# Pairing the one-hot lookup evacuations on ScalarE, and reordering the middle tiles' layer steps with one ReLU issued inside a gram step

A Trainium2 kernel in raw Bass, reviewed for correctness before it was run.

## The reference

~~~python
import numpy as np
import jax
import jax.numpy as jnp
def _softmax(x, axis=-1):
    return jax.nn.softmax(x, axis=axis)
def _gelu(x):
    return jax.nn.gelu(x, approximate=True)
def _silu(x):
    return jax.nn.silu(x)
def _sigmoid(x):
    return jax.nn.sigmoid(x)
def _layernorm(x, axis=-1, eps=1e-05):
    m = jnp.mean(x, axis=axis, keepdims=True)
    v = jnp.var(x, axis=axis, keepdims=True)
    return (x - m) / jnp.sqrt(v + eps)
def _scatter_add(tgt, idx, src, axis=0):
    return tgt.at[idx].add(src)
def _segment_sum(src, seg, n):
    return jax.ops.segment_sum(src, seg, n)
kernel_name = 'mk_dlrm_tower_d1_rec_r8_766735'
def setup_inputs(seed: int=0):
    np.random.seed(seed)
    _w = jnp.asarray
    def _rec_inputs():
        import jax
        import jax.numpy as jnp
        _tk = jax.random.key(seed)
        ids = jnp.stack([jax.random.randint(jax.random.fold_in(_tk, 200 + f), (512,), 0, v, jnp.int32) for f, v in enumerate([12500, 125000, 1250, 12500, 1000, 1000, 1000, 12500, 12500, 1250, 12500, 1250, 1000, 1250, 1250, 1250, 1000, 12500, 1250, 12500, 12500, 1250, 1250, 1000, 1250, 1250])], axis=1)
        tbl_0 = 0.05 * jax.random.normal(jax.random.fold_in(_tk, 500 + 0), (12500, 128), jnp.float32)
        tbl_1 = 0.05 * jax.random.normal(jax.random.fold_in(_tk, 500 + 1), (125000, 128), jnp.float32)
        tbl_2 = 0.05 * jax.random.normal(jax.random.fold_in(_tk, 500 + 2), (1250, 128), jnp.float32)
        tbl_3 = 0.05 * jax.random.normal(jax.random.fold_in(_tk, 500 + 3), (12500, 128), jnp.float32)
        tbl_4 = 0.05 * jax.random.normal(jax.random.fold_in(_tk, 500 + 4), (1000, 128), jnp.float32)
        tbl_5 = 0.05 * jax.random.normal(jax.random.fold_in(_tk, 500 + 5), (1000, 128), jnp.float32)
        tbl_6 = 0.05 * jax.random.normal(jax.random.fold_in(_tk, 500 + 6), (1000, 128), jnp.float32)
        tbl_7 = 0.05 * jax.random.normal(jax.random.fold_in(_tk, 500 + 7), (12500, 128), jnp.float32)
        tbl_8 = 0.05 * jax.random.normal(jax.random.fold_in(_tk, 500 + 8), (12500, 128), jnp.float32)
        tbl_9 = 0.05 * jax.random.normal(jax.random.fold_in(_tk, 500 + 9), (1250, 128), jnp.float32)
        tbl_10 = 0.05 * jax.random.normal(jax.random.fold_in(_tk, 500 + 10), (12500, 128), jnp.float32)
        tbl_11 = 0.05 * jax.random.normal(jax.random.fold_in(_tk, 500 + 11), (1250, 128), jnp.float32)
        tbl_12 = 0.05 * jax.random.normal(jax.random.fold_in(_tk, 500 + 12), (1000, 128), jnp.float32)
        tbl_13 = 0.05 * jax.random.normal(jax.random.fold_in(_tk, 500 + 13), (1250, 128), jnp.float32)
        tbl_14 = 0.05 * jax.random.normal(jax.random.fold_in(_tk, 500 + 14), (1250, 128), jnp.float32)
        tbl_15 = 0.05 * jax.random.normal(jax.random.fold_in(_tk, 500 + 15), (1250, 128), jnp.float32)
        tbl_16 = 0.05 * jax.random.normal(jax.random.fold_in(_tk, 500 + 16), (1000, 128), jnp.float32)
        tbl_17 = 0.05 * jax.random.normal(jax.random.fold_in(_tk, 500 + 17), (12500, 128), jnp.float32)
        tbl_18 = 0.05 * jax.random.normal(jax.random.fold_in(_tk, 500 + 18), (1250, 128), jnp.float32)
        tbl_19 = 0.05 * jax.random.normal(jax.random.fold_in(_tk, 500 + 19), (12500, 128), jnp.float32)
        tbl_20 = 0.05 * jax.random.normal(jax.random.fold_in(_tk, 500 + 20), (12500, 128), jnp.float32)
        tbl_21 = 0.05 * jax.random.normal(jax.random.fold_in(_tk, 500 + 21), (1250, 128), jnp.float32)
        tbl_22 = 0.05 * jax.random.normal(jax.random.fold_in(_tk, 500 + 22), (1250, 128), jnp.float32)
        tbl_23 = 0.05 * jax.random.normal(jax.random.fold_in(_tk, 500 + 23), (1000, 128), jnp.float32)
        tbl_24 = 0.05 * jax.random.normal(jax.random.fold_in(_tk, 500 + 24), (1250, 128), jnp.float32)
        tbl_25 = 0.05 * jax.random.normal(jax.random.fold_in(_tk, 500 + 25), (1250, 128), jnp.float32)
        _rk = jax.random.fold_in(_tk, 7)
        r_dense = -0.000520686 + 1.00062 * jax.random.normal(jax.random.fold_in(_rk, 101), (512, 128), jnp.float32)
        W_top1 = 0.0456912 * jax.random.normal(jax.random.fold_in(_tk, 801), (479, 512), jnp.float32)
        W_top2 = 0.0441942 * jax.random.normal(jax.random.fold_in(_tk, 802), (512, 256), jnp.float32)
        W_top3 = 0.0625 * jax.random.normal(jax.random.fold_in(_tk, 803), (256, 1), jnp.float32)
        b_top1 = jnp.zeros((512,), jnp.float32)
        b_top2 = jnp.zeros((256,), jnp.float32)
        return (r_dense, ids, tbl_0, tbl_1, tbl_2, tbl_3, tbl_4, tbl_5, tbl_6, tbl_7, tbl_8, tbl_9, tbl_10, tbl_11, tbl_12, tbl_13, tbl_14, tbl_15, tbl_16, tbl_17, tbl_18, tbl_19, tbl_20, tbl_21, tbl_22, tbl_23, tbl_24, tbl_25, W_top1, b_top1, W_top2, b_top2, W_top3)
    r_dense, ids, tbl_0, tbl_1, tbl_2, tbl_3, tbl_4, tbl_5, tbl_6, tbl_7, tbl_8, tbl_9, tbl_10, tbl_11, tbl_12, tbl_13, tbl_14, tbl_15, tbl_16, tbl_17, tbl_18, tbl_19, tbl_20, tbl_21, tbl_22, tbl_23, tbl_24, tbl_25, W_top1, b_top1, W_top2, b_top2, W_top3 = _rec_inputs()
    def _L0_rec_setup():
        import jax, jax.numpy as jnp
        import numpy as np
        B, NUM_EMBS, D = (2048, 26, 128)
        key = jax.random.key(seed)
        k1, k2 = jax.random.split(key)
        dense = jax.random.normal(k1, (B, D), dtype=jnp.float32)
        embs = jax.random.normal(k2, (B, NUM_EMBS, D), dtype=jnp.float32)
        return {'dense': dense, 'embs': embs}
    _L0_rec_all = _L0_rec_setup()
    _L0_rec_in = {k: v for k, v in _L0_rec_all.items() if k in ()}
    del _L0_rec_all
    return {'r_dense': r_dense, 'ids': ids, 'tbl_0': tbl_0, 'tbl_1': tbl_1, 'tbl_2': tbl_2, 'tbl_3': tbl_3, 'tbl_4': tbl_4, 'tbl_5': tbl_5, 'tbl_6': tbl_6, 'tbl_7': tbl_7, 'tbl_8': tbl_8, 'tbl_9': tbl_9, 'tbl_10': tbl_10, 'tbl_11': tbl_11, 'tbl_12': tbl_12, 'tbl_13': tbl_13, 'tbl_14': tbl_14, 'tbl_15': tbl_15, 'tbl_16': tbl_16, 'tbl_17': tbl_17, 'tbl_18': tbl_18, 'tbl_19': tbl_19, 'tbl_20': tbl_20, 'tbl_21': tbl_21, 'tbl_22': tbl_22, 'tbl_23': tbl_23, 'tbl_24': tbl_24, 'tbl_25': tbl_25, 'W_top1': W_top1, 'b_top1': b_top1, 'W_top2': W_top2, 'b_top2': b_top2, 'W_top3': W_top3}
def reference(r_dense, ids, tbl_0, tbl_1, tbl_2, tbl_3, tbl_4, tbl_5, tbl_6, tbl_7, tbl_8, tbl_9, tbl_10, tbl_11, tbl_12, tbl_13, tbl_14, tbl_15, tbl_16, tbl_17, tbl_18, tbl_19, tbl_20, tbl_21, tbl_22, tbl_23, tbl_24, tbl_25, W_top1, b_top1, W_top2, b_top2, W_top3):
    import jax
    import jax.numpy as jnp
    def _L0_rec_ref(dense, embs):
        import jax, jax.numpy as jnp
        import numpy as np
        B, NUM_EMBS, D = (2048, 26, 128)
        T = jnp.concatenate([dense[:, None, :], embs], axis=1)
        N = T.shape[1]
        Z = jnp.einsum('bnd,bmd->bnm', T, T)
        iu0, iu1 = jnp.triu_indices(N, k=1)
        return Z[:, iu0, iu1]
    e = jnp.stack([tbl_0[ids[:, 0]], tbl_1[ids[:, 1]], tbl_2[ids[:, 2]], tbl_3[ids[:, 3]], tbl_4[ids[:, 4]], tbl_5[ids[:, 5]], tbl_6[ids[:, 6]], tbl_7[ids[:, 7]], tbl_8[ids[:, 8]], tbl_9[ids[:, 9]], tbl_10[ids[:, 10]], tbl_11[ids[:, 11]], tbl_12[ids[:, 12]], tbl_13[ids[:, 13]], tbl_14[ids[:, 14]], tbl_15[ids[:, 15]], tbl_16[ids[:, 16]], tbl_17[ids[:, 17]], tbl_18[ids[:, 18]], tbl_19[ids[:, 19]], tbl_20[ids[:, 20]], tbl_21[ids[:, 21]], tbl_22[ids[:, 22]], tbl_23[ids[:, 23]], tbl_24[ids[:, 24]], tbl_25[ids[:, 25]]], axis=1)
    z = _L0_rec_ref(r_dense, e)
    z = z.reshape(z.shape[0], -1)
    h = jnp.concatenate([z, r_dense], axis=1)
    h = jnp.maximum(h @ W_top1 + b_top1, 0.0)
    h = jnp.maximum(h @ W_top2 + b_top2, 0.0)
    y = h @ W_top3
    return y
_drawn_inputs = setup_inputs
def setup_inputs(seed=0):
    import zlib
    import numpy as np
    out = dict(_drawn_inputs(seed))
    spreads = {'b_top1': (0.0, 0.1), 'b_top2': (0.0, 0.1)}
    factors = {}
    for name, (base, spread) in spreads.items():
        noise = np.random.default_rng([zlib.crc32(name.encode()), seed]).standard_normal(out[name].shape)
        drawn = base * np.exp(spread * noise) if base else spread * noise
        out[name] = jnp.asarray(drawn.astype(out[name].dtype))
    for name, factor in factors.items():
        out[name] = (out[name] * factor).astype(out[name].dtype)
    return out
~~~

## The kernel before

This version passed the check below.

~~~python
from contextlib import ExitStack
import concourse.bass as bass
from concourse import mybir
P = 128
BATCH = 512
TILES = BATCH // P
D = 128
SIZES = [12500, 125000, 1250, 12500, 1000, 1000, 1000, 12500, 12500, 1250, 12500, 1250, 1000, 1250, 1250, 1250, 1000,
         12500, 1250, 12500, 12500, 1250, 1250, 1000, 1250, 1250]
FIELDS = len(SIZES)
PLACES = FIELDS + 1
PAD = 32
SAMPLES = 4
H1 = 512
H2 = 256
ONEHOT = [4, 5, 6, 12, 16, 23, 2, 9, 11, 13, 14, 15]
K_OH = len(ONEHOT)
OH_ROWS = P
OH_CHUNKS = [-(-SIZES[f] // OH_ROWS) for f in ONEHOT]
KINDS = sorted(set(OH_CHUNKS))
MOST = max(OH_CHUNKS)
TABLES = 5
VECTOR_ROWS = [(2, 2), (2, 3), (3, 0), (3, 2)]
IDS = 5
HEADED = 2
HEAD = 3
PARTS = 3
HOTS = 8
GROUP = 4
CHUNKS_PER_ROW = 3
CHUNKS_BEHIND = 14
GATHER_AFTER = {37: ("gram", 1), 38: ("burst", 2), 40: ("gram", 2), 41: ("burst", 3), 42: ("gram", 3),
                43: ("burst", 4), 44: ("gram", 4), 48: ("burst", 5), 50: ("gram", 5), 52: ("burst", 6), 53: ("gram", 6)}
ACT_EVERY = 5
DENSE_AFTER = 5
COPIED_AFTER = 8
ROWS_AFTER = {4: [(0, 0)], 5: [(0, 1)], 6: [(0, 2)], 7: [(0, 3)], 8: [(1, 0)], 9: [(1, 1)]}
GATHERED = [f for f in range(FIELDS) if f not in ONEHOT]
PLACE_FIELDS = ONEHOT + GATHERED
FIRST = 1 + K_OH
ROW_TILES = TILES
LOOKUP_BANKS = 6
GROUPS = [(a, min(4, PLACES - a)) for a in range(FIRST, PLACES, 4)]
CHUNKS = 3
QUADS = P // PAD
LOW = FIELDS - QUADS * CHUNKS
SMALL = LOW - QUADS * CHUNKS
HIGH_ROWS = [LOW + CHUNKS * (g + 1) for g in range(QUADS)]
LOW_ROWS = [LOW - CHUNKS * g for g in range(QUADS)]
LOW_AT = [PAD - n for n in LOW_ROWS]
SMALL_AT = [PAD * (QUADS - SMALL + n) + HIGH_ROWS[QUADS - SMALL + n] for n in range(SMALL)]
MOVES = QUADS + SMALL
SCALAR_MOVES = 2
SHARED_MOVES = 3
PIECES = H2 // P
BLOCKS = H1 // P
BIAS_AT = PAD + HIGH_ROWS[1]
HALVES = 2
COUPLE = 2
COUPLED = PAD + FIELDS
GRAM_BANKS = 4
BANK = 512
QH = P // SAMPLES // HALVES
ACT_SAMPLES = 2
WARM_UP = 19
LOW_PARTS = {(i, OH_CHUNKS[i] // 2 + 1): (i + 1, 0, OH_CHUNKS[i + 1]) for i in range(1, K_OH - 1)}
LOW_PARTS.update({(0, 0): (0, 0, HEAD), (0, 4): (0, HEAD, OH_CHUNKS[0]), (0, 5): (1, 0, HEAD),
                  (1, 1): (1, HEAD, OH_CHUNKS[1])})
def timeline():
    steps = []
    for i in range(K_OH):
        steps.append(("onehot", 0, i))
        steps += [("rows", t, g) for t, g in ROWS_AFTER.get(i, [])]
    steps += [("rows", 1, 2), ("burst", 0, 0), ("rows", 1, 3), ("gram", 0, 0), ("rows", 2, 0), ("burst", 0, 1),
              ("dense", 0, 0), ("gram", 0, 1), ("burst", 1, 0), ("rows", 2, 1), ("gram", 1, 0), ("burst", 1, 1),
              ("gram", 1, 1), ("layer1", 0, 0), ("rows", 2, 2), ("layer1", 0, 1), ("rows", 2, 3), ("layer2", 0, 0),
              ("burst", 2, 0), ("gram", 2, 0), ("dense", 1, 0), ("burst", 2, 1), ("layer1", 1, 0), ("gram", 2, 1),
              ("layer1", 1, 1), ("rows", 3, 0), ("rows", 3, 1), ("dense", 2, 0), ("rows", 3, 2), ("layer1", 2, 0),
              ("rows", 3, 3), ("layer1", 2, 1), ("burst", 3, 0), ("gram", 3, 0), ("burst", 3, 1), ("gram", 3, 1),
              ("layer2", 1, 0), ("layer2", 2, 0), ("dense", 3, 0), ("layer1", 3, 0), ("layer2", 3, 0), ("turn", 0, 0),
              ("layer3", 3, 0)]
    return steps
STEPS = timeline()
def banks_filled(step):
    return sum(kind == "rows" for kind, _, _ in STEPS[:STEPS.index(step) + 1])
def rows_copied(n, vector):
    made = [(t, g) for kind, t, g in STEPS if kind == "rows"][:n]
    return sum((step in VECTOR_ROWS) == vector for step in made)
def first_hot(i):
    return sum(OH_CHUNKS[:i])
def ends_group(k):
    return k % GROUP == GROUP - 1 or k + 1 in [first_hot(i + 1) for i in range(K_OH)]
def groups_used(n):
    return sum(ends_group(k) for k in range(n - 1)) + 1
def chunks_first(j):
    return min(j * CHUNKS_PER_ROW - CHUNKS_BEHIND, first_hot(K_OH))
def split_parts(i, c):
    return i + min(i, HEADED) + (1 if i >= HEADED or c < HEAD else 2)
def by_both(t, u):
    return t == TILES - 1 and u % 2 == 1
def units_ready(t, u):
    if by_both(t, u):
        return u // 2 + 1
    return t + 1 + (u // 2 if t == TILES - 1 else 0)
def by_scalar(k):
    return k % ACT_EVERY == ACT_EVERY - 1
def hots_made(k, scalar):
    return sum(by_scalar(x) == scalar for x in range(k + 1))
def dlrm_tower(nc, dense, ids, ids_oh, tbls, small, w1, w2, tail, ends, out):
    f32, f32r, i32 = mybir.dt.float32, mybir.dt.float32r, mybir.dt.int32
    ALU, ACT = mybir.AluOpType, mybir.ActivationFunctionType
    with ExitStack() as ctx:
        def sb(name, shape, dt=f32):
            return ctx.enter_context(nc.sbuf_tensor(name, shape, dt))
        def pb(name, shape):
            return ctx.enter_context(nc.psum_tensor(name, shape, f32))
        def sem(name):
            return ctx.enter_context(nc.semaphore(name))
        idx = sb("idx", [P, TILES, len(GATHERED)], i32)
        dense_t = sb("dense_t", [D, BATCH])
        rows = sb("rows", [P, ROW_TILES, len(GATHERED), D])
        XT = sb("XT", [P, BATCH, PAD])
        Zt = sb("Zt", [P, TILES, CHUNKS, P])
        w1_sb = sb("w1_sb", [P, CHUNKS + 1, H1])
        w2_sb = sb("w2_sb", [P, BLOCKS, H2])
        tail_sb = sb("tail_sb", [P, 2, PIECES])
        ident = sb("ident", [P, P])
        h2 = sb("h2", [P, PIECES, P])
        ends_sb = sb("ends_sb", [P, 2, H2])
        h2_sum_sb = sb("h2_sum_sb", [P, H2])
        y_column = sb("y_column", [P, TILES - 1])
        y = sb("y", [1, P])
        y_rows = sb("y_rows", [TILES - 1, P])
        ids_bc = sb("ids_bc", [OH_ROWS, IDS, BATCH], i32)
        rownum_i = sb("rownum_i", [OH_ROWS, len(KINDS), MOST], i32)
        rownum = sb("rownum", [OH_ROWS, len(KINDS), MOST])
        minus_row = sb("minus_row", [OH_ROWS, len(KINDS), MOST])
        table = sb("table", [OH_ROWS, TABLES, MOST * D])
        t_hi = sb("t_hi", [OH_ROWS, PARTS, MOST * D], f32r)
        t_lo = sb("t_lo", [OH_ROWS, PARTS, MOST * D], f32r)
        hot = sb("hot", [OH_ROWS, HOTS, BATCH], f32r)
        apart = sb("apart", [OH_ROWS, 2, BATCH])
        Zlow = table.rearrange("p t w -> p (t w)")[0:LOW, 0:2 * LOW * P].rearrange("p (t n b) -> p t n b", t=2, n=LOW)
        h1 = apart.rearrange("p t (u b) -> p t u b", b=P)
        tp = pb("tp", [P, 2, BATCH])
        work = pb("work", [P, LOOKUP_BANKS, BANK])
        gr = work[:, 0:GRAM_BANKS, :].rearrange("p (h k) (q n) -> p h (k q) n", h=HALVES, n=COUPLE * PAD)
        l2 = work[:, GRAM_BANKS, :]
        l1 = work[:, GRAM_BANKS + 1, :].rearrange("p (u b) -> p u b", b=P)
        idx_in, dense_in, w1_in, w2_in = sem("idx_in"), sem("dense_in"), sem("w1_in"), sem("w2_in")
        ids_in = [sem(f"ids_in{i}") for i in range(K_OH)]
        tail_in = [sem(f"tail_in{i}") for i in range(HEADED)]
        table_in = [sem(f"table_in{i}") for i in range(K_OH)]
        rows_in = [[sem(f"rows_in{t}_{g}") for g in range(len(GROUPS))] for t in range(TILES)]
        low_in = [sem(f"low_in{t}") for t in range(TILES)]
        tail_in_last, ends_in = sem("tail_in_last"), sem("ends_in")
        low_in_pool, y_out = sem("low_in_pool"), sem("y_out")
        ident_zero, ident_ready, xt_ready, zt_ready = (
            sem("ident_zero"), sem("ident_ready"), sem("xt_ready"), sem("zt_ready"))
        iota_ready, rownum_ready = sem("iota_ready"), sem("rownum_ready")
        hi_ready, lo_ready, apart_ready = sem("hi_ready"), sem("lo_ready"), sem("apart_ready")
        hot_dve, hot_act, hot_used = sem("hot_dve"), sem("hot_act"), sem("hot_used")
        lookup_copied, last_copied, dense_copied = sem("lookup_copied"), sem("last_copied"), sem("dense_copied")
        tp_full, tp_act, tp_dve = sem("tp_full"), sem("tp_act"), sem("tp_dve")
        gram_full, gram_dve, gram_act = sem("gram_full"), sem("gram_dve"), sem("gram_act")
        burst_done = sem("burst_done")
        low_dve, low_act = sem("low_dve"), sem("low_act")
        l1_part, l1_full, h1_ready, l2_full = sem("l1_part"), sem("l1_full"), sem("h1_ready"), sem("l2_full")
        h1_act, h2_act = sem("h1_act"), sem("h2_act")
        h2_sum, h2_ready, l3_full, y_ready = sem("h2_sum"), sem("h2_ready"), sem("l3_full"), sem("y_ready")
        turn_full, rows_ready, last_ready = sem("turn_full"), sem("rows_ready"), sem("last_ready")
        def lookup_bank(i):
            return work[:, i % LOOKUP_BANKS, :]
        def l1_block(t, u):
            if t < TILES - 1:
                return l1[:, u, :]
            if u < COUPLE:
                return tp[:, u, 0:P]
            return work[:, u - COUPLE, 0:P]
        def l2_block(t, v):
            if t < TILES - 1:
                return l2[:, 0:H2] if t < TILES - 2 else work[:, GRAM_BANKS + 1, 0:H2]
            return work[:, GRAM_BANKS - 1 - v, 0:P]
        l3 = tp[0:1, 0, P:2 * P]
        y_turned = tp[0:TILES - 1, 1, P:2 * P]
        block = ctx.enter_context(nc.Block())
        def low_stars(queue, t, quadrants, moved):
            queue.wait_ge(low_dve, HALVES * (t + 1))
            queue.wait_ge(low_act, HALVES * (t + 1))
            queue.wait_ge(zt_ready, 1)
            for g in quadrants:
                n = LOW_ROWS[g]
                queue.dma_start(Zt[PAD * g + LOW_AT[g]:PAD * (g + 1), t, :, :].rearrange("n c b -> n (c b)"),
                                Zlow[0:n, t % 2, n - CHUNKS:n, :].rearrange("n c b -> n (c b)")).then_inc(moved, 16)
        @block.sync
        def _(sp):
            def table_ids(i):
                if i >= IDS:
                    sp.wait_ge(hot_used, groups_used(first_hot(i - IDS + 1)))
                sp.dma_start(ids_bc[:, i % IDS, :],
                             ids_oh[i, :, :]).then_inc(ids_in[i], 16)
            sp.dma_start(idx[:], ids.rearrange("p (t f) -> p t f", t=TILES)).then_inc(idx_in, 16)
            table_ids(0)
            for i in range(K_OH):
                n = OH_CHUNKS[i]
                if i >= TABLES:
                    sp.wait_ge(lo_ready, split_parts(i - TABLES, MOST))
                for part, (c0, c1) in enumerate([(0, HEAD), (HEAD, n)] if i < HEADED else [(0, n)]):
                    if i == 0 and part == 0:
                        continue
                    sp.dma_start(table[:, i % TABLES, c0 * D:c1 * D],
                                 small[i][:, c0 * D:c1 * D]).then_inc(table_in[i] if part == 0 else tail_in[i], 16)
                if i > 0:
                    table_ids(i)
                if i == DENSE_AFTER:
                    sp.dma_start(dense_t[:], dense).then_inc(dense_in, 16)
            sp.dma_start(w1_sb[:], w1).then_inc(w1_in, 16)
            sp.dma_start(w2_sb[:], w2.rearrange("(j p) k -> p j k", p=P)).then_inc(w2_in, 16)
            sp.dma_start(tail_sb[:], tail).then_inc(tail_in_last, 16)
            sp.dma_start(ends_sb[:], ends.broadcast_to((P, 2 * H2)).rearrange("p (e k) -> p e k", e=2)).then_inc(ends_in, 16)
            for t in range(TILES):
                low_stars(sp, t, range(QUADS - (SHARED_MOVES if t == TILES - 1 else SCALAR_MOVES)), low_in[t])
                for n, at in enumerate(SMALL_AT):
                    sp.dma_start(Zt[at:at + 1, t, n:SMALL, :],
                                 Zlow[n:n + 1, t % 2, n:SMALL, :]).then_inc(low_in[t], 16)
            sp.wait_ge(rows_ready, 1)
            sp.dma_start(out[0:(TILES - 1) * P, :].rearrange("(t p) o -> t (p o)", t=TILES - 1), y_rows[:]).then_inc(y_out, 16)
            sp.wait_ge(last_ready, 1)
            sp.dma_start(out[(TILES - 1) * P:BATCH, :].rearrange("p o -> o p"), y[:]).then_inc(y_out, 16)
            sp.wait_ge(y_out, 16 * 2)
        @block.gpsimd
        def _(pool):
            nc.gpsimd.memset(ident[:], 0.0).then_inc(ident_zero, 1)
            for v, n in enumerate(KINDS):
                nc.gpsimd.iota(rownum_i[:, v, :], pattern=[[1, MOST]], base=0,
                               channel_multiplier=n).then_inc(iota_ready, 1)
            pool.wait_ge(ident_zero, 1)
            nc.gpsimd.affine_select(out=ident[:], in_=ident[:], compare_op=ALU.not_equal, fill=1.0, base=0,
                                    pattern=[[-1, P]], channel_multiplier=1).then_inc(ident_ready, 1)
            nc.gpsimd.memset(Zt[:], 1.0).then_inc(zt_ready, 1)
            def row_turn(j):
                if 0 < chunks_first(j) and chunks_first(j - 1) < first_hot(K_OH):
                    pool.wait_ge(hot_used, groups_used(chunks_first(j)))
                if j in GATHER_AFTER:
                    kind, n = GATHER_AFTER[j]
                    if kind == "burst":
                        pool.wait_ge(burst_done, n)
                    else:
                        pool.wait_ge(gram_full, n)
            pool.wait_ge(idx_in, 16)
            for t in range(TILES):
                for g, (a, n) in enumerate(GROUPS):
                    for place in range(a, a + n):
                        f = PLACE_FIELDS[place - 1]
                        row_turn(t * len(GATHERED) + place - FIRST)
                        nc.gpsimd.indirect_dma_start(
                            rows[:, t, place - FIRST, :], None, tbls[f],
                            bass.IndirectOffsetOnAxis(ap=idx[:, t, place - FIRST:place - FIRST + 1], axis=0)).then_inc(rows_in[t][g], 16)
            low_stars(nc.gpsimd, TILES - 1, range(QUADS - SHARED_MOVES, QUADS), low_in_pool)
        @block.tensor
        def _(pe):
            banks, halves = 0, 0
            def from_dense(t, u):
                nc.tensor.matmul(l1_block(t, u), w1_sb[:, CHUNKS, u * P:(u + 1) * P], dense_t[:, t * P:(t + 1) * P],
                                 start=t == TILES - 1 or u == 0, stop=False)
            def from_pairs(t, u):
                for c in range(CHUNKS):
                    last = nc.tensor.matmul(l1_block(t, u), w1_sb[:, c, u * P:(u + 1) * P],
                                            Zt[:, t, c, :], start=False,
                                            stop=c == CHUNKS - 1 and (t == TILES - 1 or u == BLOCKS - 1))
                return last
            def couples(t, i, half, first, end):
                for q in range(first, end):
                    for s in range(0, SAMPLES, COUPLE):
                        b = t * P + (i * SAMPLES + s) * QH + COUPLE * q
                        last = nc.tensor.matmul(gr[PAD * s:PAD * s + COUPLED, half, q, 0:COUPLE * FIELDS],
                                                XT[:, b:b + COUPLE, :].rearrange("d s n -> d (s n)")[:, 0:COUPLED],
                                                XT[:, b:b + COUPLE, 1:PLACES], start=True, stop=True)
                return last
            def rows_moved(n):
                if rows_copied(n, False):
                    pe.wait_ge(tp_act, rows_copied(n, False))
                if rows_copied(n, True):
                    pe.wait_ge(tp_dve, rows_copied(n, True))
            pe.wait_ge(ident_ready, 1)
            for _ in range(WARM_UP):
                nc.tensor.transpose(l1[:, 0, :], ident[:], ident[:])
            for kind, t, i in STEPS:
                tile = slice(t * P, (t + 1) * P)
                bank = banks % 2
                if kind == "rows":
                    if banks >= 2:
                        rows_moved(banks - 1)
                    banks += 1
                if kind == "rows":
                    a, n = GROUPS[i]
                    pe.wait_ge(rows_in[t][i], 16 * n)
                    for j in range(n):
                        last = nc.tensor.transpose(tp[:, bank, j * P:(j + 1) * P],
                                                   rows[:, t, a + j - FIRST, :], ident[:])
                    last.then_inc(tp_full, 1)
                elif kind == "onehot":
                    n = OH_CHUNKS[i]
                    if i >= LOOKUP_BANKS:
                        pe.wait_ge(lookup_copied, i - LOOKUP_BANKS + 1)
                    bank = lookup_bank(i)
                    for c in range(n):
                        k = first_hot(i) + c
                        if c == 0 or (i < HEADED and c == HEAD):
                            pe.wait_ge(hi_ready, split_parts(i, c))
                            pe.wait_ge(lo_ready, split_parts(i, c))
                        pe.wait_ge(hot_act if by_scalar(k) else hot_dve, hots_made(k, by_scalar(k)))
                        nc.tensor.matmul(bank, t_hi[:, i % PARTS, c * D:(c + 1) * D], hot[:, k % HOTS, :],
                                         start=c == 0, stop=False)
                        last = nc.tensor.matmul(bank, t_lo[:, i % PARTS, c * D:(c + 1) * D],
                                                hot[:, k % HOTS, :], start=False, stop=c == n - 1)
                        if ends_group(k):
                            last.then_inc(hot_used, 1)
                elif kind == "burst":
                    rows_moved(banks_filled(("rows", t, len(GROUPS) - 1)))
                    if halves == 0:
                        pe.wait_ge(lookup_copied, K_OH - 1)
                        pe.wait_ge(last_copied, 1)
                        pe.wait_ge(dense_copied, 1)
                        pe.wait_ge(xt_ready, 1)
                    if halves >= HALVES:
                        pe.wait_ge(gram_dve, halves - HALVES + 1)
                        pe.wait_ge(gram_act, halves - HALVES + 1)
                    couples(t, i, halves % HALVES, 0, QH // 2).then_inc(burst_done, 1)
                elif kind == "gram":
                    couples(t, i, halves % HALVES, QH // 2, QH).then_inc(gram_full, 1)
                    halves += 1
                elif kind == "dense":
                    if t == 0:
                        pe.wait_ge(lookup_copied, K_OH)
                        pe.wait_ge(w1_in, 16)
                        pe.wait_ge(dense_in, 16)
                    elif t < TILES - 1:
                        pe.wait_ge(h1_ready, t)
                    else:
                        pe.wait_ge(gram_dve, HALVES * TILES - 1)
                        pe.wait_ge(gram_act, HALVES * TILES - 1)
                        rows_moved(banks)
                    for u in range(BLOCKS):
                        from_dense(t, u)
                elif kind == "layer1" and t == TILES - 1:
                    pe.wait_ge(gram_dve, HALVES * TILES)
                    pe.wait_ge(gram_act, HALVES * TILES)
                    pe.wait_ge(low_in[t], 16 * (MOVES - SHARED_MOVES))
                    pe.wait_ge(low_in_pool, 16 * SHARED_MOVES)
                    for u in range(BLOCKS):
                        from_pairs(t, u).then_inc(l1_full, 1)
                elif kind == "layer1":
                    if i == 0:
                        pe.wait_ge(gram_dve, HALVES * (t + 1))
                        pe.wait_ge(gram_act, HALVES * (t + 1))
                        pe.wait_ge(low_in[t], 16 * MOVES)
                    for u in range(i * BLOCKS // 2, (i + 1) * BLOCKS // 2):
                        last = from_pairs(t, u)
                    last.then_inc(l1_part, 1)
                elif kind == "layer2" and t < TILES - 1:
                    if t == 0:
                        pe.wait_ge(w2_in, 16)
                    elif t == 1:
                        pe.wait_ge(y_ready, 1)
                    pe.wait_ge(h1_ready, t + 1)
                    for u in range(BLOCKS):
                        last = nc.tensor.matmul(l2_block(t, 0), h1[:, t % 2, u, :], w2_sb[:, u, :], start=u == 0,
                                                stop=u == BLOCKS - 1)
                    last.then_inc(l2_full, 1)
                elif kind == "layer2":
                    for v in range(PIECES):
                        for u in range(BLOCKS):
                            if by_both(t, u):
                                pe.wait_ge(h1_act, units_ready(t, u))
                            else:
                                pe.wait_ge(h1_ready, units_ready(t, u))
                            last = nc.tensor.matmul(l2_block(t, v), w2_sb[:, u, v * P:(v + 1) * P],
                                                    h1[:, t % 2, u, :], start=u == 0, stop=u == BLOCKS - 1)
                        last.then_inc(l2_full, 1)
                elif kind == "layer3":
                    for v in range(PIECES):
                        if v == 0:
                            pe.wait_ge(h2_ready, 1)
                        else:
                            pe.wait_ge(h2_act, 1)
                        last = nc.tensor.matmul(l3, tail_sb[:, 1, v:v + 1], h2[:, v, :], start=v == 0,
                                                stop=v == PIECES - 1)
                    last.then_inc(l3_full, 1)
                elif kind == "turn":
                    pe.wait_ge(y_ready, TILES - 1)
                    nc.tensor.transpose(y_turned, y_column[:], ident[:]).then_inc(turn_full, 1)
        def column(s):
            return s % COUPLE * FIELDS
        def copy_low(copy, t, h, half, s):
            first = h * SAMPLES * QH + s // COUPLE * COUPLE * QH + s % COUPLE
            end = first + COUPLE * QH - 1
            return copy(Zlow[:, t % 2, :, first:end:COUPLE],
                        gr[PAD * s:PAD * s + LOW, half, :, column(s):column(s) + LOW].rearrange("n q m -> n m q"))
        def copy_high(copy, t, h, half, s):
            first = h * SAMPLES * QH + s // COUPLE * COUPLE * QH + s % COUPLE
            end = first + COUPLE * QH - 1
            for g, n in enumerate(HIGH_ROWS):
                last = copy(Zt[PAD * g:PAD * g + n, t, :, first:end:COUPLE],
                            gr[PAD * s:PAD * s + n, half, :, column(s) + n - CHUNKS:column(s) + n].rearrange("n q c -> n c q"))
            return last
        def copy_rows(copy, t, g):
            a, n = GROUPS[g]
            bank = (banks_filled(("rows", t, g)) - 1) % 2
            return copy(XT[:, t * P:(t + 1) * P, a:a + n],
                        tp[:, bank, 0:n * P].rearrange("p (n b) -> p b n", n=n))
        @block.scalar
        def _(act):
            halves = 0
            def high_part(i, c0, c1):
                act.wait_ge(tail_in[i] if i < HEADED and c0 else table_in[i], 16)
                if i >= PARTS:
                    act.wait_ge(hot_used, groups_used(first_hot(i - PARTS + 1)))
                nc.scalar.copy(t_hi[:, i % PARTS, c0 * D:c1 * D],
                               table[:, i % TABLES, c0 * D:c1 * D]).then_inc(hi_ready, 1)
            mine = [k for k in range(first_hot(K_OH)) if by_scalar(k)]
            table_of = [i for i in range(K_OH) for _ in range(OH_CHUNKS[i])]
            def mine_in(i):
                return [k for k in mine if table_of[k] == i]
            def distance(j):
                i = table_of[mine[j]]
                act.wait_ge(ids_in[i], 16)
                act.wait_ge(rownum_ready, 2)
                if j >= 2:
                    act.wait_ge(hot_act, j - 1)
                c = mine[j] - first_hot(i)
                nc.scalar.activation(apart[:, j % 2, :], ids_bc[:, i % IDS, :], ACT.Abs,
                                     bias=minus_row[:, KINDS.index(OH_CHUNKS[i]), c:c + 1]).then_inc(apart_ready, 1)
            def one_hot(k):
                j = mine.index(k)
                act.wait_ge(apart_ready, j + 1)
                if k >= HOTS:
                    act.wait_ge(hot_used, groups_used(k - HOTS + 1))
                nc.scalar.activation(hot[:, k % HOTS, :], apart[:, j % 2, :], ACT.Relu, bias=1.0,
                                     scale=-1.0).then_inc(hot_act, 1)
                if 0 < j < len(mine) - 1:
                    distance(j + 1)
            def copy_lookups(i):
                act.wait_ge(hot_used, groups_used(first_hot(i + 1)))
                if i == K_OH - 1:
                    nc.scalar.copy(XT[:, 0:P, 1 + i], lookup_bank(i)[:, 0:P]).then_inc(last_copied, 1)
                    nc.scalar.copy(XT[:, P:BATCH, 1 + i], lookup_bank(i)[:, P:BATCH]).then_inc(lookup_copied, 1)
                else:
                    nc.scalar.copy(XT[:, :, 1 + i], lookup_bank(i)).then_inc(lookup_copied, 1)
            nc.scalar.dma_start(table[:, 0, 0:HEAD * D], small[0][:, 0:HEAD * D]).then_inc(table_in[0], 16)
            high_part(0, 0, HEAD)
            distance(0)
            high_part(0, HEAD, OH_CHUNKS[0])
            one_hot(mine_in(0)[0])
            high_part(1, 0, HEAD)
            distance(1)
            high_part(1, HEAD, OH_CHUNKS[1])
            for kind, t, i in STEPS:
                if kind == "onehot":
                    rest = mine_in(i)[1:]
                    if rest and i < HEADED:
                        one_hot(rest[0])
                    if i < HEADED:
                        one_hot(mine_in(i + 1)[0])
                    if i + 2 < K_OH:
                        high_part(i + 2, 0, OH_CHUNKS[i + 2])
                    if rest and i >= HEADED:
                        one_hot(rest[0])
                    if i:
                        copy_lookups(i - 1)
                    for k in rest[1:]:
                        one_hot(k)
                    if HEADED <= i < K_OH - 1:
                        one_hot(mine_in(i + 1)[0])
                    if i == K_OH - 1:
                        copy_lookups(i)
                elif kind == "gram":
                    if halves == 0:
                        act.wait_ge(zt_ready, 1)
                    if i == 0 and t >= 2:
                        act.wait_ge(low_in[t - 2], 16 * MOVES)
                    act.wait_ge(gram_full, halves + 1)
                    first, second = range(SAMPLES - ACT_SAMPLES, SAMPLES)
                    copy_low(nc.scalar.copy, t, i, halves % HALVES, first)
                    copy_low(nc.scalar.copy, t, i, halves % HALVES, second).then_inc(low_act, 1)
                    if t == TILES - 1 and i == 1:
                        copy_high(nc.scalar.copy, t, 0, (halves - 1) % HALVES, second).then_inc(gram_act, 1)
                    copy_high(nc.scalar.copy, t, i, halves % HALVES, first)
                    if t < TILES - 1 or i == 1:
                        copy_high(nc.scalar.copy, t, i, halves % HALVES, second).then_inc(gram_act, 1)
                    if t < TILES - 1 and i == 1:
                        low_stars(nc.scalar, t, range(QUADS - SCALAR_MOVES, QUADS), low_in[t])
                    halves += 1
                elif kind == "rows" and (t, i) not in VECTOR_ROWS:
                    act.wait_ge(tp_full, banks_filled((kind, t, i)))
                    copy_rows(nc.scalar.copy, t, i).then_inc(tp_act, 1)
                elif kind == "layer1" and t == TILES - 1:
                    act.wait_ge(l2_full, t - 1)
                    for u in range(1, BLOCKS, 2):
                        act.wait_ge(l1_full, 1 + u)
                        nc.scalar.activation(h1[:, t % 2, u, :], l1_block(t, u), ACT.Relu).then_inc(h1_act, 1)
                elif kind == "layer2" and t == TILES - 1:
                    act.wait_ge(tail_in_last, 16)
                    act.wait_ge(l2_full, t + PIECES)
                    nc.scalar.activation(h2[:, 1, :], l2_block(t, 1), ACT.Relu,
                                         bias=tail_sb[:, 0, 1:2]).then_inc(h2_act, 1)
        @block.vector
        def _(dve):
            halves = 0
            nc.vector.memset(XT[:, :, PLACES:PAD], 0.0).then_inc(xt_ready, 1)
            dve.wait_ge(iota_ready, len(KINDS))
            nc.vector.tensor_copy(rownum[:], rownum_i[:]).then_inc(rownum_ready, 1)
            nc.vector.tensor_scalar(minus_row[:], rownum_i[:], -1.0, None, ALU.mult).then_inc(rownum_ready, 1)
            dve.wait_ge(rownum_ready, 2)
            def low_part(i, c0, c1):
                dve.wait_ge(hi_ready, split_parts(i, c0))
                if i >= PARTS:
                    dve.wait_ge(hot_used, groups_used(first_hot(i - PARTS + 1)))
                nc.vector.tensor_tensor(t_lo[:, i % PARTS, c0 * D:c1 * D], table[:, i % TABLES, c0 * D:c1 * D],
                                        t_hi[:, i % PARTS, c0 * D:c1 * D].bitcast(f32),
                                        ALU.subtract).then_inc(lo_ready, 1)
            def end_tile(t):
                if t == 0:
                    dve.wait_ge(ends_in, 16)
                else:
                    dve.wait_ge(y_ready, t)
                dve.wait_ge(l2_full, t + 1)
                nc.vector.tensor_tensor(h2_sum_sb[:], l2_block(t, 0), ends_sb[:, 0, :], ALU.add).then_inc(h2_sum, 1)
                dve.wait_ge(h2_sum, t + 1)
                nc.vector.scalar_tensor_tensor(out=h2_sum_sb[:], in0=h2_sum_sb[:], scalar=0.0, in1=ends_sb[:, 1, :],
                                               op0=ALU.max, op1=ALU.mult,
                                               accum_out=y_column[:, t:t + 1]).then_inc(y_ready, 1)
            low_part(*LOW_PARTS[0, 0])
            for kind, t, i in STEPS:
                if kind == "onehot":
                    dve.wait_ge(ids_in[i], 16)
                    for c in range(OH_CHUNKS[i]):
                        if (i, c) in LOW_PARTS and i + c:
                            low_part(*LOW_PARTS[i, c])
                        k = first_hot(i) + c
                        if not by_scalar(k):
                            if k >= HOTS:
                                dve.wait_ge(hot_used, groups_used(k - HOTS + 1))
                            v = KINDS.index(OH_CHUNKS[i])
                            nc.vector.tensor_scalar(hot[:, k % HOTS, :], ids_bc[:, i % IDS, :],
                                                    rownum[:, v, c:c + 1], None,
                                                    ALU.is_equal).then_inc(hot_dve, 1)
                    if i == COPIED_AFTER:
                        dve.wait_ge(dense_in, 16)
                        nc.vector.tensor_copy(XT[:, :, 0], dense_t[:]).then_inc(dense_copied, 1)
                elif kind == "rows" and (t, i) in VECTOR_ROWS:
                    dve.wait_ge(tp_full, banks_filled((kind, t, i)))
                    copy_rows(nc.vector.tensor_copy, t, i).then_inc(tp_dve, 1)
                elif kind == "gram":
                    if halves == 0:
                        dve.wait_ge(zt_ready, 1)
                    if i == 0 and t >= 2:
                        dve.wait_ge(low_in[t - 2], 16 * MOVES)
                    dve.wait_ge(gram_full, halves + 1)
                    first, second = range(SAMPLES - ACT_SAMPLES)
                    copy_low(nc.vector.tensor_copy, t, i, halves % HALVES, first)
                    copy_low(nc.vector.tensor_copy, t, i, halves % HALVES, second).then_inc(low_dve, 1)
                    if t == TILES - 1 and i == 1:
                        copy_high(nc.vector.tensor_copy, t, 0, (halves - 1) % HALVES, second).then_inc(gram_dve, 1)
                    copy_high(nc.vector.tensor_copy, t, i, halves % HALVES, first)
                    if t < TILES - 1 or i == 1:
                        copy_high(nc.vector.tensor_copy, t, i, halves % HALVES, second).then_inc(gram_dve, 1)
                    halves += 1
                elif kind == "layer1" and i == (1 if t < TILES - 1 else 0):
                    if t >= 2:
                        dve.wait_ge(l2_full, t - 1)
                    if t < TILES - 1:
                        dve.wait_ge(l1_part, 2 * (t + 1))
                        nc.vector.tensor_scalar(h1[:, t % 2, :, :], l1[:], 0.0, None, ALU.max).then_inc(h1_ready, 1)
                    else:
                        for u in range(0, BLOCKS, 2):
                            dve.wait_ge(l1_full, 1 + u)
                            nc.vector.tensor_scalar(h1[:, t % 2, u, :], l1_block(t, u), 0.0, None,
                                                    ALU.max).then_inc(h1_ready, 1)
                            if u == 0:
                                end_tile(TILES - 2)
                elif kind == "layer2" and t < TILES - 2:
                    end_tile(t)
                elif kind == "layer2" and t == TILES - 1:
                    dve.wait_ge(tail_in_last, 16)
                    dve.wait_ge(l2_full, t + 1)
                    nc.vector.tensor_scalar(h2[:, 0, :], l2_block(t, 0), tail_sb[:, 0, 0:1], 0.0,
                                            ALU.add, ALU.max).then_inc(h2_ready, 1)
                elif kind == "layer3":
                    dve.wait_ge(l3_full, 1)
                    nc.vector.tensor_copy(y[:], l3).then_inc(last_ready, 1)
                elif kind == "turn":
                    dve.wait_ge(turn_full, 1)
                    nc.vector.tensor_copy(y_rows[:], y_turned).then_inc(rows_ready, 1)
def kernel(**inputs):
    import numpy as np
    import concourse.bacc as bacc
    from concourse import mybir as mb
    from concourse.bass_utils import run_bass_kernel_spmd as run
    nc = bacc.Bacc("TRN2", target_bir_lowering=False, num_devices=1)
    place_of = {0: 0, **{f + 1: 1 + i for i, f in enumerate(PLACE_FIELDS)}}
    top1 = np.asarray(inputs["W_top1"])
    w1 = np.zeros((P, CHUNKS + 1, H1), top1.dtype)
    pairs = [sorted((place_of[n], place_of[m])) for n in range(PLACES) for m in range(n + 1, PLACES)]
    for row, (n, m) in enumerate(pairs):
        if m > LOW:
            g, c = divmod(m - LOW - 1, CHUNKS)
            w1[PAD * g + n, c] = top1[row]
        elif m > SMALL:
            g, c = divmod(m - SMALL - 1, CHUNKS)
            g = QUADS - 1 - g
            w1[PAD * g + LOW_AT[g] + n, c] = top1[row]
        else:
            w1[SMALL_AT[n], m - 1] = top1[row]
    w1[BIAS_AT, CHUNKS - 1] = np.asarray(inputs["b_top1"])
    w1[:, CHUNKS] = top1[len(pairs):]
    ids = np.asarray(inputs["ids"])
    arrays = {"dense": np.asarray(inputs["r_dense"]).T, "ids": ids[:, GATHERED].reshape(TILES, P, -1).transpose(1, 0, 2).reshape(P, -1), "ids_oh": np.broadcast_to(ids[:, ONEHOT].T[:, None, :], (K_OH, OH_ROWS, BATCH)), "w1": w1, "w2": inputs["W_top2"],
              "tail": np.stack([np.asarray(inputs["b_top2"]).reshape(PIECES, P).T,
                                np.asarray(inputs["W_top3"]).reshape(PIECES, P).T], axis=1),
              "ends": np.concatenate([np.asarray(inputs["b_top2"]).reshape(1, H2),
                                      np.asarray(inputs["W_top3"]).reshape(1, H2)], axis=1)}
    arrays.update({f"tbl_{f}": inputs[f"tbl_{f}"] for f in GATHERED})
    for i, f in enumerate(ONEHOT):
        padded = np.zeros((OH_ROWS * OH_CHUNKS[i], D), np.asarray(inputs[f"tbl_{f}"]).dtype)
        padded[:SIZES[f]] = np.asarray(inputs[f"tbl_{f}"])
        arrays[f"small_{i}"] = padded.reshape(OH_ROWS, OH_CHUNKS[i] * D)
    arrays = {n: np.ascontiguousarray(a) for n, a in arrays.items()}
    aps = {n: nc.dram_tensor(n, a.shape, mb.dt.from_np(a.dtype), kind="ExternalInput").ap() for n, a in arrays.items()}
    out = nc.dram_tensor("y_out_dram", (BATCH, 1), mb.dt.float32, kind="ExternalOutput").ap()
    dlrm_tower(nc, aps["dense"], aps["ids"], aps["ids_oh"], {f: aps[f"tbl_{f}"] for f in GATHERED},
               [aps[f"small_{i}"] for i in range(K_OH)], aps["w1"], aps["w2"], aps["tail"], aps["ends"], out)
    r = run(nc, [arrays], core_ids=[0])
    return r.results[0]["y_out_dram"]
~~~

## The change

The one-hot lookup results are now taken out of PSUM two banks at a time, so ScalarE pays the fixed cost of a copy seven times instead of thirteen and writes two adjacent columns of `XT` per copy. The waits on `lookup_copied` are recounted in pairs. The timeline moves `layer2` of tile 1 ahead of tile 3's bursts and shifts some `rows` steps. Tile 1's first-layer ReLU now runs on VectorE between the low and high copies of gram (2, 1), so that the next dense step can start sooner.

~~~diff
--- before.py
+++ after.py
@@ -31,16 +31,18 @@
 CHUNKS_BEHIND = 14
 GATHER_AFTER = {37: ("gram", 1), 38: ("burst", 2), 40: ("gram", 2), 41: ("burst", 3), 42: ("gram", 3),
                 43: ("burst", 4), 44: ("gram", 4), 48: ("burst", 5), 50: ("gram", 5), 52: ("burst", 6), 53: ("gram", 6)}
 ACT_EVERY = 5
+RELU_INSIDE = (2, 1)
 DENSE_AFTER = 5
 COPIED_AFTER = 8
 ROWS_AFTER = {4: [(0, 0)], 5: [(0, 1)], 6: [(0, 2)], 7: [(0, 3)], 8: [(1, 0)], 9: [(1, 1)]}
 GATHERED = [f for f in range(FIELDS) if f not in ONEHOT]
 PLACE_FIELDS = ONEHOT + GATHERED
 FIRST = 1 + K_OH
 ROW_TILES = TILES
 LOOKUP_BANKS = 6
+PAIR = 2
 GROUPS = [(a, min(4, PLACES - a)) for a in range(FIRST, PLACES, 4)]
 CHUNKS = 3
 QUADS = P // PAD
 LOW = FIELDS - QUADS * CHUNKS
@@ -72,13 +74,13 @@
         steps.append(("onehot", 0, i))
         steps += [("rows", t, g) for t, g in ROWS_AFTER.get(i, [])]
     steps += [("rows", 1, 2), ("burst", 0, 0), ("rows", 1, 3), ("gram", 0, 0), ("rows", 2, 0), ("burst", 0, 1),
               ("dense", 0, 0), ("gram", 0, 1), ("burst", 1, 0), ("rows", 2, 1), ("gram", 1, 0), ("burst", 1, 1),
-              ("gram", 1, 1), ("layer1", 0, 0), ("rows", 2, 2), ("layer1", 0, 1), ("rows", 2, 3), ("layer2", 0, 0),
+              ("gram", 1, 1), ("layer1", 0, 0), ("layer1", 0, 1), ("rows", 2, 2), ("rows", 2, 3), ("layer2", 0, 0),
               ("burst", 2, 0), ("gram", 2, 0), ("dense", 1, 0), ("burst", 2, 1), ("layer1", 1, 0), ("gram", 2, 1),
-              ("layer1", 1, 1), ("rows", 3, 0), ("rows", 3, 1), ("dense", 2, 0), ("rows", 3, 2), ("layer1", 2, 0),
-              ("rows", 3, 3), ("layer1", 2, 1), ("burst", 3, 0), ("gram", 3, 0), ("burst", 3, 1), ("gram", 3, 1),
-              ("layer2", 1, 0), ("layer2", 2, 0), ("dense", 3, 0), ("layer1", 3, 0), ("layer2", 3, 0), ("turn", 0, 0),
+              ("layer1", 1, 1), ("rows", 3, 0), ("rows", 3, 1), ("dense", 2, 0), ("layer2", 1, 0), ("layer1", 2, 0),
+              ("rows", 3, 2), ("layer1", 2, 1), ("rows", 3, 3), ("burst", 3, 0), ("gram", 3, 0), ("burst", 3, 1),
+              ("gram", 3, 1), ("layer2", 2, 0), ("dense", 3, 0), ("layer1", 3, 0), ("layer2", 3, 0), ("turn", 0, 0),
               ("layer3", 3, 0)]
     return steps
 STEPS = timeline()
 def banks_filled(step):
@@ -301,9 +303,9 @@
                     last.then_inc(tp_full, 1)
                 elif kind == "onehot":
                     n = OH_CHUNKS[i]
                     if i >= LOOKUP_BANKS:
-                        pe.wait_ge(lookup_copied, i - LOOKUP_BANKS + 1)
+                        pe.wait_ge(lookup_copied, (i - LOOKUP_BANKS) // PAIR + 1)
                     bank = lookup_bank(i)
                     for c in range(n):
                         k = first_hot(i) + c
                         if c == 0 or (i < HEADED and c == HEAD):
@@ -318,9 +320,9 @@
                             last.then_inc(hot_used, 1)
                 elif kind == "burst":
                     rows_moved(banks_filled(("rows", t, len(GROUPS) - 1)))
                     if halves == 0:
-                        pe.wait_ge(lookup_copied, K_OH - 1)
+                        pe.wait_ge(lookup_copied, K_OH // PAIR - 1)
                         pe.wait_ge(last_copied, 1)
                         pe.wait_ge(dense_copied, 1)
                         pe.wait_ge(xt_ready, 1)
                     if halves >= HALVES:
@@ -331,9 +333,9 @@
                     couples(t, i, halves % HALVES, QH // 2, QH).then_inc(gram_full, 1)
                     halves += 1
                 elif kind == "dense":
                     if t == 0:
-                        pe.wait_ge(lookup_copied, K_OH)
+                        pe.wait_ge(lookup_copied, K_OH // PAIR)
                         pe.wait_ge(w1_in, 16)
                         pe.wait_ge(dense_in, 16)
                     elif t < TILES - 1:
                         pe.wait_ge(h1_ready, t)
@@ -440,14 +442,14 @@
                                      scale=-1.0).then_inc(hot_act, 1)
                 if 0 < j < len(mine) - 1:
                     distance(j + 1)
             def copy_lookups(i):
-                act.wait_ge(hot_used, groups_used(first_hot(i + 1)))
-                if i == K_OH - 1:
-                    nc.scalar.copy(XT[:, 0:P, 1 + i], lookup_bank(i)[:, 0:P]).then_inc(last_copied, 1)
-                    nc.scalar.copy(XT[:, P:BATCH, 1 + i], lookup_bank(i)[:, P:BATCH]).then_inc(lookup_copied, 1)
-                else:
-                    nc.scalar.copy(XT[:, :, 1 + i], lookup_bank(i)).then_inc(lookup_copied, 1)
+                bank = i % LOOKUP_BANKS
+                act.wait_ge(hot_used, groups_used(first_hot(i + PAIR)))
+                for samples in [slice(0, BATCH)] if i + PAIR < K_OH else [slice(0, P), slice(P, BATCH)]:
+                    last = nc.scalar.copy(XT[:, samples, 1 + i:1 + i + PAIR],
+                                          work[:, bank:bank + PAIR, samples].rearrange("p n b -> p b n"))
+                    last.then_inc(lookup_copied if samples.stop == BATCH else last_copied, 1)
             nc.scalar.dma_start(table[:, 0, 0:HEAD * D], small[0][:, 0:HEAD * D]).then_inc(table_in[0], 16)
             high_part(0, 0, HEAD)
             distance(0)
             high_part(0, HEAD, OH_CHUNKS[0])
@@ -465,16 +467,16 @@
                     if i + 2 < K_OH:
                         high_part(i + 2, 0, OH_CHUNKS[i + 2])
                     if rest and i >= HEADED:
                         one_hot(rest[0])
-                    if i:
-                        copy_lookups(i - 1)
+                    if i and i % PAIR == 0:
+                        copy_lookups(i - PAIR)
                     for k in rest[1:]:
                         one_hot(k)
                     if HEADED <= i < K_OH - 1:
                         one_hot(mine_in(i + 1)[0])
                     if i == K_OH - 1:
-                        copy_lookups(i)
+                        copy_lookups(i - 1)
                 elif kind == "gram":
                     if halves == 0:
                         act.wait_ge(zt_ready, 1)
                     if i == 0 and t >= 2:
@@ -529,8 +531,13 @@
                 dve.wait_ge(h2_sum, t + 1)
                 nc.vector.scalar_tensor_tensor(out=h2_sum_sb[:], in0=h2_sum_sb[:], scalar=0.0, in1=ends_sb[:, 1, :],
                                                op0=ALU.max, op1=ALU.mult,
                                                accum_out=y_column[:, t:t + 1]).then_inc(y_ready, 1)
+            def first_relu(t):
+                if t >= 2:
+                    dve.wait_ge(l2_full, t - 1)
+                dve.wait_ge(l1_part, 2 * (t + 1))
+                nc.vector.tensor_scalar(h1[:, t % 2, :, :], l1[:], 0.0, None, ALU.max).then_inc(h1_ready, 1)
             low_part(*LOW_PARTS[0, 0])
             for kind, t, i in STEPS:
                 if kind == "onehot":
                     dve.wait_ge(ids_in[i], 16)
@@ -559,27 +566,27 @@
                     dve.wait_ge(gram_full, halves + 1)
                     first, second = range(SAMPLES - ACT_SAMPLES)
                     copy_low(nc.vector.tensor_copy, t, i, halves % HALVES, first)
                     copy_low(nc.vector.tensor_copy, t, i, halves % HALVES, second).then_inc(low_dve, 1)
+                    if (t, i) == RELU_INSIDE:
+                        first_relu(t - 1)
                     if t == TILES - 1 and i == 1:
                         copy_high(nc.vector.tensor_copy, t, 0, (halves - 1) % HALVES, second).then_inc(gram_dve, 1)
                     copy_high(nc.vector.tensor_copy, t, i, halves % HALVES, first)
                     if t < TILES - 1 or i == 1:
                         copy_high(nc.vector.tensor_copy, t, i, halves % HALVES, second).then_inc(gram_dve, 1)
                     halves += 1
-                elif kind == "layer1" and i == (1 if t < TILES - 1 else 0):
-                    if t >= 2:
-                        dve.wait_ge(l2_full, t - 1)
-                    if t < TILES - 1:
-                        dve.wait_ge(l1_part, 2 * (t + 1))
-                        nc.vector.tensor_scalar(h1[:, t % 2, :, :], l1[:], 0.0, None, ALU.max).then_inc(h1_ready, 1)
-                    else:
-                        for u in range(0, BLOCKS, 2):
-                            dve.wait_ge(l1_full, 1 + u)
-                            nc.vector.tensor_scalar(h1[:, t % 2, u, :], l1_block(t, u), 0.0, None,
-                                                    ALU.max).then_inc(h1_ready, 1)
-                            if u == 0:
-                                end_tile(TILES - 2)
+                elif kind == "layer1" and t < TILES - 1:
+                    if i == 1 and t + 1 != RELU_INSIDE[0]:
+                        first_relu(t)
+                elif kind == "layer1":
+                    dve.wait_ge(l2_full, t - 1)
+                    for u in range(0, BLOCKS, 2):
+                        dve.wait_ge(l1_full, 1 + u)
+                        nc.vector.tensor_scalar(h1[:, t % 2, u, :], l1_block(t, u), 0.0, None,
+                                                ALU.max).then_inc(h1_ready, 1)
+                        if u == 0:
+                            end_tile(TILES - 2)
                 elif kind == "layer2" and t < TILES - 2:
                     end_tile(t)
                 elif kind == "layer2" and t == TILES - 1:
                     dve.wait_ge(tail_in_last, 16)
~~~

## The check

The check is the build for the chip, then a run in the instruction-level simulator with its race detector on. The run must end, and the outputs must be finite and agree with the reference within bounds. The ways it can end:

A. it passes
B. a data race: two accesses to the same memory (SBUF, PSUM or DRAM) that nothing orders, a PSUM bank conflict among them
C. a semaphore race: a wait that different increments can meet, or an increment or clear that is not ordered with a wait and can change what the wait sees
D. deadlock or hang: instructions wait on each other for ever, whether the build finds the cycle, the simulator stops, or the run times out
E. NaN or inf turns up in an output or on the way
F. wrong values: finite, but they differ from the reference by more than the check allows
G. a read of memory that was never written or still holds another tile's data, or an access out of bounds
H. the build refuses the kernel: no space, an operand or instruction that the hardware rules do not allow, or a check of the builder such as low-precision accumulation
I. the chip stops the program with an error

## The review, before the run

**Lookup banks (the largest change).** The chunk counts are 8 for the first six one-hot tables and 10 for the other six. ScalarE calls `copy_lookups(i - PAIR)` at steps 2, 4, 6, 8 and 10, and `copy_lookups(10)` at step 11, so six pairs are copied.
- Each pair waits `hot_used >= groups_used(first_hot(i + PAIR))`. That value is reached only by the last matmul of the pair's second table, and PE finishes in order, so both banks are complete.
- On reuse, PE waits `(i - LOOKUP_BANKS) // PAIR + 1`, which is 1, 1, 2, 2, 3, 3 for tables 6 to 11. Table 6 reuses bank 0 and table 7 reuses bank 1, both in pair 1. Tables 10 and 11 reuse banks 4 and 5, in pair 3. Every value matches.
- While ScalarE reads a pair, PE can write only the other four banks, so no bank is shared.

**First burst.** It writes bank 0 and reads tile 0 of `XT`. `lookup_copied >= 5` covers tables 0 to 9 and so frees banks 0–3. `last_copied >= 1` covers samples 0–127 of tables 10 and 11. The remaining samples and banks 4 and 5 are covered by `lookup_copied >= 6` in dense (0, 0), which PE runs before burst (1, 0) and, the warm-up transposes apart, before anything writes `l1` or `l2`.

**Shapes.** `work[:, bank:bank + PAIR, samples]` with bank in {0, 2, 4} stays inside six banks. Source and destination are both [128, samples, 2]. Reading two banks in one ScalarE instruction already occurs in `copy_low`. The free size is 1024 elements, within the limit. `slice.stop` selects the right semaphore: 128 gives `last_copied`, 512 gives `lookup_copied`.

**Deadlock in the one-hot phase.** The odd steps lose a wait and the even steps keep the value they had. `high_part(i + 2)` already waits for `first_hot(i)`. The guards on `hot`, `apart` and `t_hi` are their own waits and do not lean on the removed ones.

**ReLU inside gram (2, 1) (the place deserving least trust).** VectorE blocks there on `l1_part >= 4`, which PE gives at layer1 (1, 1).
- Before that, PE needs `gram_dve >= 4` (burst (2, 1) and layer1 (1, 0)), `h1_ready >= 1`, and `low_in[1]`. None depends on the copies still pending in this gram step.
- `low_dve` is incremented before the ReLU, so the queues moving low rows are not held.
- The later branch skips tile 1 (`t + 1 != RELU_INSIDE[0]`). ReLUs therefore run once each for tiles 0, 1 and 2, and `h1_ready` still reads 1, 2, 3.
- Dense (2, 0) rewrites bank 5 only after `h1_ready >= 2`.

**Earlier layer2 (1, 0).** It writes bank 4 after `y_ready >= 1`, when `end_tile(0)` has read it, and after `h1_ready >= 2`. It comes between dense (2, 0) and layer1 (2, 0). Its `start` clears bits in bank 4 only, so the open group in bank 5 survives; the Trainium skill's PSUM page limits that clear to the output's own bank. `end_tile(1)` on VectorE needs `l2_full >= 2`. PE reaches that needing from VectorE only increments given before `end_tile(1)`, such as the `tp_dve` increments of rows (2, 2) and (2, 3), `y_ready` 1 and `h1_ready` 2, so there is no cycle.

**h1 slots.** Tile 2 rewrites slot 0 after `l2_full >= 1`. Tile 3 rewrites slot 1 after `l2_full >= 2` on both VectorE and ScalarE. Layer2 (2, 0) takes bank 5 after `h1_ready >= 3`.

**Row transposes.** The relative order of the sixteen `rows` steps is unchanged, so the bank parity and `banks_filled` agree. Rows (3, 2) needs `rows_moved(13)`, hence `tp_dve >= 3`, which VectorE gives before `end_tile(1)`. Its gathers wait at most for `gram_full >= 6`, and gram (2, 1) precedes it.

**Semaphores, numerics, memory.** `lookup_copied` and `last_copied` each have one incrementing engine. The arithmetic is unchanged. All columns of `XT` are still written: column 0, 1–12 in pairs, 13–26, and the zero padding.

Chances: A 0.93, B 0.02, C 0.01, D 0.02, E 0.003, F 0.007, G 0.003, H 0.005, I 0.002.

Forecast: A

## The result

The version passed the check. It also gave the right result on a Trainium2 chip.

## Which parts matter

Each of these was run through the same check:

- the change without its part at lines 322 to 335 (from `pe.wait_ge(lookup_copied, K_OH - 1)`) of the kernel before: deadlocked ("DeadlockException: Deadlock detected! / simulate(): machine quiescent with 18 timeline(s) still parked — deadlock: /   core 0 I-1453: parked on SemWait { wait: SyncWait { sync_type: semaphore, id: 169, ant_name: Some("tp_full"), wait_mode: sem_ge_imm, wait_value: Some(8), wait_reg: None }, receive_overhead_ns: 8 }")
- the change without its part at lines 444 to 470 (from `act.wait_ge(hot_used, groups_used(first_hot(i + 1)))`) of the kernel before: failed with a data race ("RaceCondition: Single-core race (core 0) / WRITE(XT) without proper synchronization with prior op WRITE(XT) which is Activation instruction #74, but this WRITE is only synchronized with Activation instructions through #72. / Prior Instruction I-1458 : ACT TensorCopy wait:S[hot_used]>=27 out=[dt.float32@XT_set+11:[[16384, 128], [32, 512]]] in=[dt.float32@work_set+2048:[[3072, 128], [1, 512]]]  update:S[lookup_copied]++1")
- the change without its part at lines 563 to 581 (from `if t == TILES - 1 and i == 1:`) of the kernel before: passed the check

## Why

**Counts on `lookup_copied`.** The counter now ends at 6, not 12. The first burst waits `pe.wait_ge(lookup_copied, K_OH // PAIR - 1)`, which is 5, and dense (0, 0) waits 6.

The run without lines 322 to 335 keeps 11 and 12 there, and it deadlocked on `tp_full` with `wait_value: Some(8)`.
- Rows (1, 3) is the eighth rows step, and ScalarE takes its copy. On PE, burst (0, 0) stands before rows (1, 3).
- ScalarE therefore waits for the transpose of rows (1, 3), while PE, earlier in its own code, waits for an eleventh increment that never comes.
- The printed text names only the `tp_full` wait. PE's place is read from the code.

**Bank reuse.** Table `i` waits `(i - LOOKUP_BANKS) // PAIR + 1`, giving 1, 1, 2, 2, 3, 3 for tables 6 to 11.
- The old count would ask 6 of table 11, and the sixth increment itself waits for table 11 to end. That would be a cycle (not run).
- The reuse is ordered a second time. `high_part(i)` is issued at step `i - 2`. The pair holding table `i - 6` is copied at step `i - 4` or earlier on the same in-order engine, and PE waits `hi_ready` before the table's first matmul.

**The copy itself.** `act.wait_ge(hot_used, groups_used(first_hot(i + PAIR)))` is met only when the second table of the pair has ended. For the last pair, waiting on `i + 1` would let ScalarE read bank 5 before table 11 is complete (not run); before the earlier copies, `high_part` or `one_hot` on ScalarE has already waited as far. The Trainium skill's page "Advanced Engine Details and Errata" allows one instruction to read several PSUM banks.

**Body and call sites belong together.** The run without lines 444 to 470 failed with a race of `WRITE(XT)` against `WRITE(XT)`.
- The prior write has `XT_set+11`, `work_set+2048` and `hot_used` at 27. Those are the column, bank and group count of table 10.
- The named lines stop before the last call, which stays `copy_lookups(i - 1)`. With the old body, table 10 is then copied once in the middle of step 11 and again at its end, with nothing between the two on ScalarE.
- The second write is not printed, so this is inferred from the code. The run does not test the pair waits one by one.

**First burst and dense (0, 0).** Five pairs free banks 0 to 3, and `last_copied` covers samples 0 to 127 of tables 10 and 11. Banks 4 and 5 and the other samples are covered by the count of 6 at dense (0, 0), which stands before burst (1, 0). That order holds a second time: rows (2, 0), earlier on PE, waits for `tp_act` 7, which ScalarE gives after its last pair copy.

**Aliases.** `Zlow` lies on `table`, and `h1` lies on `apart`. Every `high_part` and `one_hot` precedes the last pair copy on ScalarE. The first gram waits for `last_copied` through PE, and the first ReLU for `lookup_copied` at 6, so the old readers on ScalarE are done; VectorE's `low_part` reads of `table` are covered by PE's `lo_ready` waits.

**ReLU inside gram (2, 1).** VectorE waits there for `l1_part` 4. PE needs `gram_dve` 4 for that, and VectorE has already given 5. Calling `first_relu(t)` would need `l1_part` 6, and layer1 (2, 0) waits for `gram_dve` 6, which comes later in this same gram step: a deadlock (not run). The run without lines 563 to 581 puts the ReLU back after the copies and passes, so that placement is not needed for correctness.

**Moved layer2 (1, 0).** It writes bank 4 after `y_ready` 1, while the open sum of tile 2 lies in bank 5.

**Not settled.** No run leaves out only the timeline order or only the reuse count. Nothing shown gives a speed.

## On a chip

The version gave the right result on a Trainium2 chip, so for the inputs of that run nothing is left open about values. The Trainium skill's page "PSUM — Partial Sum Buffer" says that engines meeting in one bank and quadrant raise an error or return wrong data depending on timing. One good run therefore adds less than the waits in the code, and the time saved is not shown.

## The review in hindsight

The forecast was right. Two steps decided it: the reuse counts "1, 1, 2, 2, 3, 3 for tables 6 to 11", set against the pairs that hold each bank, and the list of what PE needs before `l1_part >= 4`.

The place it trusted least, the ReLU inside gram (2, 1), turned out neutral: the run without it passes. The recounted waits at the first burst and dense (0, 0) were the sensitive ones, since leaving them at the old numbers deadlocks. The review had covered both with the right values.

It has one real gap. It wrote that the guards on `apart` "are their own waits" but did not trace that `h1` lies on `apart` and `Zlow` on `table`. The later writes through those aliases are ordered partly by the recounted `lookup_copied` wait and by the `last_copied` wait, whose copy changed. The order holds, because ScalarE issues its last pair copy after all its `high_part` and `one_hot` work, and PE has waited `lo_ready` for VectorE's `low_part` reads of `table`, but the review did not show it.

It also did not notice that `hi_ready` already orders the bank reuse, which makes that place safer than it argued.

## What to carry to other kernels

When one increment comes to stand for two pieces of work, recount every wait on that semaphore against the new total. Here two waits left at the old numbers stopped the whole kernel, and the report named a different semaphore on another engine.
Change the body of a helper and all its call sites as one piece: a half-changed set raced two writes to one column of `XT`.
When a wait is moved earlier on an engine, list what the signalling engine needs first and check that the waiting engine has already given it.
